# A change to a kernel

A Trainium2 kernel in raw Bass. Each change is traced through the code before it is run; then its result is given, and at the end why.

## The inputs

The reference program's inputs, by name, type and shape:

~~~text
L0_attn_x: float32 [8, 512, 128]
L0_attn_Wq: float32 [128, 128]
L0_attn_bq: float32 [128]
L0_attn_Wk: float32 [128, 128]
L0_attn_bk: float32 [128]
L0_attn_Wv: float32 [128, 128]
L0_attn_bv: float32 [128]
L0_attn_Wl: float32 [128, 128]
L0_attn_bl: float32 [128]
L0_attn_Wo: float32 [128, 128]
L0_attn_bo: float32 [128]
L0_ffn_w_router: float32 [128, 8]
L0_ffn_w1: float32 [8, 128, 512]
L0_ffn_b1: float32 [8, 512]
L0_ffn_w2: float32 [8, 512, 128]
L0_ffn_b2: float32 [8, 128]
L1_attn_W_in: float32 [128, 512]
L1_attn_W_conv: float32 [256, 1, 3]
L1_attn_W_xproj: float32 [256, 96]
L1_attn_W_dt: float32 [64, 256]
L1_attn_b_dt: float32 [256]
L1_attn_W_out: float32 [256, 128]
L1_attn_ln_g: float32 [256]
L1_attn_ln_b: float32 [256]
L1_ffn_router_w: float32 [128, 16]
L1_ffn_gate_w: float32 [16, 128, 64]
L1_ffn_up_w: float32 [16, 128, 64]
L1_ffn_down_w: float32 [16, 64, 128]
L1_ffn_shared_gate_w: float32 [128, 128]
L1_ffn_shared_up_w: float32 [128, 128]
L1_ffn_shared_down_w: float32 [128, 128]
~~~

## The kernel

This version passes the check below. Parts that the changes do not touch are left out, as marked.

~~~python
from contextlib import ExitStack
import concourse.bass as bass
from concourse import mybir
ALU = mybir.AluOpType
ACT = mybir.ActivationFunctionType
F32 = mybir.dt.float32
F32R = mybir.dt.float32r
BF16 = mybir.dt.bfloat16
I32 = mybir.dt.int32
U32 = mybir.dt.uint32
AX_X = mybir.AxisListType.X
P = 128
B, T, E = 8, 512, 128
TILES = T // P
NE0, HID = 8, 512
HC = HID // P
# ... lines 17 to 24 left out
V_B1, V_B2 = 0, 32
V_BQ, V_BK, V_BV, V_BL = 40, 41, 42, 43
V_BDT, V_G, V_B = 44, 46, 48
NVEC = 50
N_ROWS, N_WEIGHTS = 9, 26
HB = T // 2
NSUB = (2 * (B - 1) * T + NE0 * (HB - 1)) // HB
NBLK = (NSUB + 1) // 2
NSUB = 2 * NBLK
# ... lines 34 to 48 left out
def build(nc, a, out, phases=PHASES):
    nc.disable_value_cache = True
    with ExitStack() as ctx:
# ... lines 52 to 56 left out
        bank = [pair[i // 2][:, i % 2, :] for i in range(6)]
        bank += [ctx.enter_context(nc.psum_tensor(f"bank{i}", [P, 512], F32))[:, :] for i in (6, 7)]
        x_res = sb("x_res", [P, B * TILES, E])
        xnT = [sb(f"xnT{i}", [P, T]) for i in range(2)]
        xn = sb("xn", [P, TILES, E])
        staged = [sb(f"staged{i}", [P, 2, HID]) for i in range(2)]
# ... lines 63 to 71 left out
        vecs = sb("vecs", [P, NVEC])
# ... lines 73 to 113 left out
        both_d, w_dense = (sb(k, [P, TILES, NE0]) for k in ("both_d", "w_dense"))
        iota, row_no, row_pick = sb("iota", [P, NSUB]), sb("row_no", [NE0, 1]), sb("row_pick", [NE0, NE0])
        xs_rows = nc.dram_tensor("xs_rows", (DROWS, E), F32, kind="Internal").ap()
        w_keep = nc.dram_tensor("w_keep", (P, NE0 * 4 * HID), F32, kind="Internal").ap()
# ... lines 118 to 126 left out
        def view(rows, cols, dt=F32, until=None):
            mem["count"] += 1
            return (until or mem[mem["now"]]).enter_context(nc.sbuf_tensor(f"shared{mem['count']}", [rows, cols], dt))[:, :]
# ... lines 130 to 138 left out
        w_staged = [sem(f"w_staged{i}") for i in range(4)]
# ... lines 140 to 143 left out
        def x_of(b):
            return x_res[:, bass.ds(b * TILES, TILES), :]
# ... lines 146 to 191 left out
        def base(n):
            return B * sum(p != "moe0" for p in phases[:n])
        def updates(n):
# ... lines 195 to 201 stand in the diff
                eng.wait_ge(y_stored[k], 16 * per_st[k] * (occ + 1))
        def after_phases(eng, n):
            if n and phases[n - 1] == "moe0":
                occ = phases[:n - 1].count("moe0")
                if eng is nc.tensor:
                    eng.wait_ge(moe0_sems["dve_done"], moe0_total["dve"] * (occ + 1))
                elif eng is nc.gpsimd or eng is nc.sync:
                    y_wait(eng, occ)
            elif scanned(n):
                eng.wait_ge(ssm_tail["dm_ps"], B)
            elif n:
                eng.wait_ge(x_upd, updates(n))
# ... lines 214 to 221 left out
        def gather(g, occ, b, tiles=(0, TILES)):
# ... lines 223 to 234 left out
        def combine(v, occ, b):
# ... lines 236 to 238 left out
            for k in range(2):
                for i in range(TILES):
                    t = b * TILES + i
                    last = nc.vector.scalar_tensor_tensor(out=x_res[:, t, :], in0=g[:, 2 * i + k, :], scalar=w_tok[:, t, k:k + 1],
                                                          in1=x_res[:, t, :], op0=ALU.mult, op1=ALU.add)
                last.then_inc(x_mix, 1)
                v.wait_ge(x_mix, 2 * (B * occ + b) + k + 1)
        def combine_piece(v, occ, b, j):
# ... lines 247 to 254 left out
            done = nc.vector.scalar_tensor_tensor(out=x_res[:, t, :], in0=g[:, 2 * i + k, :], scalar=w_tok[:, t, k:k + 1],
                                                  in1=x_res[:, t, :], op0=ALU.mult, op1=ALU.add)
# ... lines 257 to 301 left out
        moe0_names = ("pe_step", "act_step", "dve_step", "pool_step", "dve_chain", "w_hi", "w_lo", "w_kept", "sent0", "sent1", "pads",
                      "x_ld0", "x_ld1", "x_ld2", "xT_ps", "up_ready", "act_done", "dve_done", "down_done", "yback", "w_taken")
# ... lines 304 to 307 left out
        PE_STEPS = ("T1 T2 R1 R2 T3 T4 R3 pos0 T5 R4 T6 R5 T7 R6 T0 R7 pos1 R0 pos2 bias".split(),
                    "T0 R0 T1 R1 T2 R2 pos0 T3 R3 T4 R4 T5 R5 pos1 T6 R6 pos2 T7 R7 pos3 bias".split())
        ACT_STEPS = ("xn1 xn2 c1 c2 xn3 l1 l2 xn4 c3 xn5 c4 l3 p0 xn6 c5 l4 xn7 c6 l5 xn0 c7 l6 c0 l7 p1 l0 p2 th bias".split(),
                     "xn0 c0 l0 xn1 c1 l1 xn2 c2 l2 p0 xn3 c3 l3 xn4 c4 l4 xn5 c5 l5 p1 xn6 c6 l6 od p2 xn7 c7 l7 p3 th bias".split())
# ... lines 312 to 318 left out
        def act_at(occ, name):
            return step_at(ACT_STEPS, occ, name)
# ... lines 321 to 332 left out
        def seq_stats(v, occ, b):
            chain = route_chain(v)
            for t in range(TILES * b, TILES * (b + 1)):
                last = nc.vector.bn_stats(st_all[:, t, :], x_res[:, t, :])
# ... lines 337 to 341 left out
        def seq_stats_a(v, occ, b):
            for t in range(TILES * b, TILES * (b + 1)):
                last = nc.vector.bn_stats(st_all[:, t, :], x_res[:, t, :])
# ... lines 345 to 363 left out
        def seq_xn(occ, b):
            nc.scalar.wait_ge(rs_["pool_step"], pool_at(occ, f"sh{b}"))
            for t in range(TILES * b, TILES * (b + 1)):
                last = nc.scalar.activation(xn_rows[occ][:, t, :], x_res[:, t, :], ACT.Identity, bias=sh_all[:, t:t + 1],
                                            scale=rs_all[:, t:t + 1])
            last.then_inc(rs_["act_step"], 1)
        def seq_xn_tile(occ, b, i):
# ... lines 371 to 374 left out
            if i == TILES - 1:
                done.then_inc(rs_["act_step"], 1)
        def seq_T(occ, b, to):
            nc.tensor.wait_ge(rs_["act_step"], act_at(occ, f"xn{b}"))
# ... lines 379 to 383 left out
        def seq_copy(occ, b, at):
# ... lines 385 to 388 left out
            nc.scalar.copy(turned(occ, b)[:], at[:]).then_inc(rs_["act_step"], 1)
        def seq_R(occ, b, to):
            nc.tensor.wait_ge(rs_["act_step"], act_at(occ, f"c{b}"))
# ... lines 392 to 394 left out
        def seq_logits(occ, b, at):
            nc.scalar.wait_ge(rs_["pe_step"], pe_at(occ, f"R{b}"))
            nc.scalar.copy(z_all[:, tiles_of(b), :], at[:, 0:TILES * NE0].rearrange("p (i e) -> p i e", e=NE0)).then_inc(rs_["act_step"], 1)
# ... lines 398 to 404 left out
        def group_copy(occ, G, at):
# ... lines 406 to 409 left out
            nc.scalar.copy(pos_g[:, 0:NE0 * (nt + 1)], at[:, 0:NE0 * (nt + 1)]).then_inc(rs_["act_step"], 1)
        def pick_a(v, occ, G):
# ... lines 412 to 416 left out
            v.wait_ge(rs_["act_step"], act_at(occ, f"l{b}"))
# ... lines 418 to 439 left out
        def pick_dense(v, occ):
# ... lines 441 to 445 left out
            v.wait_ge(rs_["act_step"], act_at(occ, "l0"))
# ... lines 447 to 459 left out
        def place_a(v, occ, G, half=None):
            ts, nt, b = group(occ, G)
            chain = route_chain(v)
            if half != 1:
                v.wait_ge(rs_["act_step"], act_at(occ, f"p{G}"))
# ... lines 465 to 482 left out
        def place_b(v, occ, G, half=None):
# ... lines 484 to 501 left out
        def place_c(v, occ, G, half=None):
# ... lines 503 to 517 left out
        def group_send(g, occ, G, part=0, parts=1, pace=None):
# ... lines 519 to 522 left out
            for i in range(n):
                t = ts.start + part * n + i
                for k in range(2):
                    if pace is not None:
# ... lines 527 to 529 left out
        def weights_act(occ):
            nc.scalar.wait_ge(rs_["dve_step"], dve_at(occ, "pk3" if occ else "pkd"))
            nc.scalar.activation(th_all[:], z_all[:], ACT.Tanh, scale=0.5).then_inc(rs_["act_step"], 1)
        def odds_dense_act(occ):
            nc.scalar.wait_ge(rs_["dve_step"], dve_at(occ, "pkd"))
            nc.scalar.activation(odds[:, 0:TILES, :], z_all[:, 0:TILES, :], ACT.Exp).then_inc(rs_["act_step"], 1)
        def sum_odds(v, occ):
            ts = slice(0, TILES)
            chain = route_chain(v)
            v.wait_ge(rs_["act_step"], act_at(occ, "od"))
# ... lines 540 to 542 left out
        def odds_start(v, occ, ts):
            chain = route_chain(v)
            v.wait_ge(rs_["act_step"], act_at(occ, "th"))
# ... lines 546 to 558 left out
        def weights_dense(v, occ):
            ts = slice(0, TILES)
            chain = sum_odds(v, occ) if occ else odds_of(v, occ, ts)
            chain(nc.vector.scalar_tensor_tensor(out=w_dense[:], in0=odds[:, ts, :], scalar=0.5, in1=both_d[:], op0=ALU.mult, op1=ALU.mult))
            chain(nc.vector.tensor_tensor(w_dense[:], w_dense[:], rd_all[:, ts].unsqueeze(2).to_broadcast([P, TILES, NE0]), ALU.mult))
# ... lines 564 to 577 left out
        def moe0_phase(n):
# ... lines 579 to 585 left out
            xh = [view(P, T, F32R)]
            w_up = [view(P, 2 * HID, F32R) for _ in range(2)]
            xb = [view(P, TILES * E) for _ in range(3)]
# ... lines 589 to 596 stand in the diff
            w_stage = [staged[0][:], staged[1][:]] + [view(P, 2 * HID).rearrange("p (k h) -> p k h", k=2) for _ in range(2)]
            zeros = view(P, TILES * E)
            onehot = view(NE0, NSUB)
            b_rows = view(NE0, (HC + 1) * P)
            new_part()
            RING, LAG, UNITS, D = 8, 6, HC * ALL, NE0
            X_LATE = occ == 0
            w_down = [view(P, 2 * HID, F32R) for _ in range(2)]
            xh.append(view(P, T, F32R))
            xl.append(view(P, T, F32R))
            yb = [view(P, T) for _ in range(2)]
            with ExitStack() as gone:
# ... lines 609 to 614 stand in the diff
            def vec_act():
                nc.scalar.wait_ge(vecs_ps, 1)
                nc.scalar.copy(vecs[:], bank[7][:, 0:NVEC]).then_inc(vecs_ready, 1)
            def biases():
                nc.tensor.wait_ge(s["dve_step"], dve_at(occ, "onehot"))
                nc.tensor.wait_ge(rows_loaded, 16 * (N_ROWS + 2 * (occ + 1)))
                for c in range(HC + 1):
                    last = nc.tensor.matmul(bank[6][:, c * NSUB:(c + 1) * NSUB], b_rows[:, c * P:(c + 1) * P], onehot[:], start=True, stop=True)
                last.then_inc(s["pe_step"], 1)
            def bias_act():
                nc.scalar.wait_ge(s["pe_step"], pe_at(occ, "bias"))
                nc.scalar.copy(bias_t, bank[6][:, 0:(HC + 1) * NSUB]).then_inc(s["act_step"], 1)
            def load0(e):
                if e > 3:
                    nc.sync.wait_ge(s["w_lo"], NE0 * occ + e - 3)
                nc.sync.dma_start(w_stage[e % 4][:, 0, :], a["L0_ffn_w1"][e]).then_inc(w_staged[e % 4], 16)
                nc.sync.dma_start(w_stage[e % 4][:, 1, :].rearrange("p (c o) -> p c o", o=E),
                                  a["L0_ffn_w2"][e].rearrange("(c p) o -> p c o", p=P)).then_inc(w_staged[e % 4], 16)
            def in_pairs(m):
                return m.rearrange("p k (c h) -> p k c h", c=2)
            def w_hi_act(e):
                nc.scalar.wait_ge(w_staged[e % 4], 32 * (occ * NE0 // 4 + e // 4 + 1))
                nc.scalar.copy(w_parts[:, e, :, :, 0, :], in_pairs(w_stage[e % 4])).then_inc(s["w_hi"], 1)
            def w_lo_dve(v, e):
                v.wait_ge(s["w_hi"], NE0 * occ + e + 1)
                nc.vector.tensor_tensor(w_parts[:, e, :, :, 1, :], in_pairs(w_stage[e % 4]), w_parts[:, e, :, :, 0, :], ALU.subtract).then_inc(s["w_lo"], 1)
# ... lines 641 to 652 stand in the diff
                chain(nc.vector.tensor_reduce(row_no[:], row_pick[:], AX_X, ALU.add))
                nc.vector.tensor_copy(expert_t, ex_all[0:1, :]).then_inc(s["dve_step"], 1)
                nc.vector.tensor_scalar(onehot[:], ex_all[0:NE0, :], row_no[:], None, ALU.is_equal).then_inc(s["dve_step"], 1)
# ... lines 656 to 659 left out
            PREPS = NBLK + 1
            per_ld = [len(range(k, NBLK, 3)) for k in range(3)]
# ... lines 662 to 664 left out
            for i in range(ALL):
# ... lines 666 to 669 left out
                for c in range(HC):
                    if 0 < i < D and c == 1:
                        act_order["hh", i - 1, HC - 1] = len(act_order) + 1
# ... lines 673 to 675 left out
                    if (i, c) == (D - 1, HC - 1):
# ... lines 677 to 691 left out
            moe0_total["dve"] = len(dve_order)
            moe0_total["last_xl"] = dve_order["xl", NBLK]
            moe0_total["back"] = ALL
# ... lines 695 to 697 left out
                return len(dve_order) * occ + dve_order[what]
            U0 = UNITS * occ
            def xT_dense():
# ... lines 701 to 706 stand in the diff
                nc.tensor.wait_ge(s["dve_done"], dve_no("xl", prep(i) - 1))
                if i == D:
                    nc.tensor.wait_ge(s["act_step"], act_at(occ, "bias"))
# ... lines 710 to 720 left out
            def xh_act(i):
                q = prep(i)
                nc.scalar.wait_ge(s["xT_ps"], PREPS * occ + q + 1)
                if q > 1:
                    nc.scalar.wait_ge(s["up_ready"], U0 + HC * (i - 1))
                nc.scalar.copy(xh[q % 2][:], bank[6][:]).then_inc(s["act_done"], 1)
            def xl_dve(v, i):
                q = prep(i)
                v.wait_ge(s["act_done"], act_no("xh", q))
                nc.vector.tensor_tensor(xl[q % 2][:], bank[6][:], xh[q % 2][:], ALU.subtract).then_inc(s["dve_done"], 1)
# ... lines 731 to 749 left out
            def kv_turn_act():
                nc.scalar.wait_ge(kv_ps, 1)
                nc.scalar.copy(w_turned[:, 2 * P:3 * P], vecs[:, V_BV:V_BV + 1].to_broadcast([P, P]))
                nc.scalar.copy(w_turned[:, 0:2 * P], bank[6][:, 0:2 * P]).then_inc(kv_turned, 1)
            def kv_pe():
# ... lines 755 to 760 left out
                nc.tensor.matmul(bank[6][:, 3 * P:3 * P + 1], wl_p[:], vecs[:, V_BK:V_BK + 1], start=True, stop=True).then_inc(kv_ps, 1)
            def kv_dve(v):
# ... lines 763 to 766 left out
                nc.vector.tensor_tensor(vecs[:, V_BL:V_BL + 1], bank[6][:, 3 * P:3 * P + 1], vecs[:, V_BL:V_BL + 1], ALU.add).then_inc(kv_ready, 1)
            def hi_lo(out_bank, w, m, x_hi, x_lo, start, stop):
                at = m // 2 * HID + m % 2 * P
                w_hi, w_lo = w[:, at:at + P], w[:, at + 2 * P:at + 3 * P]
                nc.tensor.matmul(out_bank, w_hi, x_hi, start=start, stop=False)
                nc.tensor.matmul(out_bank, w_hi, x_lo, start=False, stop=False)
                return nc.tensor.matmul(out_bank, w_lo, x_hi, start=False, stop=stop)
            def up_loaded(h, k):
                return 64 * (occ + 1) + 16 * (NBLK * occ + h // 2 + 1)
            def sub(i, c):
                return 2 * (i - D) + c // 2
            def up0(i, c):
                u = HC * i + c
                if c == 0:
                    nc.tensor.wait_ge(s["dve_done"], dve_no("xl", prep(i)))
                    if dense(i) and occ:
                        nc.tensor.wait_ge(w_staged[i % 4], 32 * (3 + i // 4) + 16 * NBLK)
                    elif dense(i):
                        nc.tensor.wait_ge(s["w_lo"], i + 1)
                if not dense(i):
                    h, k = sub(i, c), c % 2
                    nc.tensor.wait_ge(w_staged[2 * (h % 2) + k], up_loaded(h, k))
                if u > 3:
                    nc.tensor.wait_ge(s["act_done"], act_no("gelu", (u - 4) // HC, c))
                q = prep(i) % 2
                if not dense(i):
                    w, at = w_up[sub(i, c) % 2], slice(c // 2 * HB, (c // 2 + 1) * HB)
                    for k in range(2):
                        m = 2 * (c % 2) + k
                        last = hi_lo(bank[u % 4][:, k * HB:(k + 1) * HB], w, m,
# ... lines 797 to 803 stand in the diff
                nc.tensor.wait_ge(s["dve_done"], dve_no("hl", i, c))
                if c == 0 and i > 1:
                    nc.tensor.wait_ge(s["act_done"], act_no("y", i - 2))
                if not dense(i):
# ... lines 808 to 810 left out
                    for k in range(2):
                        m, of = 2 * (c % 2) + k, slice(k * HB, (k + 1) * HB)
                        last = hi_lo(bank[4 + i % 2][:, at], w, m,
# ... lines 814 to 820 stand in the diff
                u = HC * i + c
                nc.scalar.wait_ge(s["up_ready"], U0 + u + 1)
# ... lines 823 to 829 stand in the diff
                    at, col = slice(k * HB, (k + 1) * HB), (2 * (c % 2) + k) * NSUB + sub(i, c)
                    last = nc.scalar.activation(hid[u % RING][:, at], bank[u % 4][:, at], ACT.Gelu_apprx_tanh, bias=bias_t[:, col:col + 1])
                last.then_inc(s["act_done"], 1)
            def hh_act(i, c):
                u = HC * i + c
                nc.scalar.wait_ge(s["act_done"], act_no("gelu", i, c))
                nc.scalar.copy(hh[u % RING][:], hid[u % RING][:]).then_inc(s["act_done"], 1)
            def hl_dve(v, i, c):
                u = HC * i + c
                if c < 2 or dense(i):
                    v.wait_ge(s["act_done"], act_no("hh", i, c))
                else:
                    v.wait_ge(s["act_done"], act_no("gelu", i, c))
# ... lines 843 to 845 left out
            def y_act(i):
                nc.scalar.wait_ge(s["down_done"], U0 + HC * (i + 1))
# ... lines 848 to 854 stand in the diff
                    last = nc.scalar.activation(yT[i % 2][:, at], bank[4 + i % 2][:, at], ACT.Identity, bias=bias_t[:, col:col + 1])
                last.then_inc(s["act_done"], 1)
            def back_pe(i):
                nc.tensor.wait_ge(s["act_done"], act_no("y", i))
                if i:
                    nc.tensor.wait_ge(s["dve_done"], dve_no("y", i - 1))
                for k in range(TILES):
                    last = nc.tensor.transpose(bank[7][:, k * P:(k + 1) * P], yT[i % 2][:, k * P:(k + 1) * P], ident[:])
                last.then_inc(s["yback"], 1)
            def y_dve(v, i):
                v.wait_ge(s["yback"], ALL * occ + i + 1)
                if dense(i):
# ... lines 867 to 873 stand in the diff
                j = i - D
                if j > 1:
                    v.wait_ge(y_stored[j % 2], 16 * (per_st[j % 2] * occ + j // 2))
                nc.vector.tensor_copy(yb[j % 2][:], bank[7][:]).then_inc(s["dve_done"], 1)
            def dense_done(v):
# ... lines 879 to 917 stand in the diff
            FIRST_ADDS = [divmod(HC * (ALL - 3) + 1 + k, HC) for k in range(2 * TILES)]
            LOW_AT = ((0, 2), (0, 3), (2, 1), (4, 0), (4, 3), (5, 3))
            def tensor(t):
                after_phases(t, n)
                f = base(n + 1)
                if occ == 0:
# ... lines 924 to 929 left out
                    t.wait_ge(s["act_step"], act_at(occ, "c1"))
                    seq_T(occ, 3, bank[0])
                    for k in range(3, B):
                        t.wait_ge(s["act_step"], act_at(occ, f"c{ORDER[0][k - 2]}"))
                        seq_T(occ, ORDER[0][k], bank[k % 2])
                        t.wait_ge(s["act_step"], act_at(occ, f"l{ORDER[0][k - 3]}"))
# ... lines 936 to 938 left out
                    xT_dense()
                    group_pos(occ, 1, bank[5])
                    t.wait_ge(s["act_step"], act_at(occ, "l6"))
# ... lines 942 to 949 stand in the diff
                    for c in range(HC):
                        u = HC * i + c
                        up0(i, c)
                        if u >= LAG:
                            down0((u - LAG) // HC, (u - LAG) % HC)
# ... lines 955 to 965 left out
                        if occ and (i, c) == (ROUTER, 1):
                            nc.tensor.wait_ge(s["dve_done"], dve_no("xl", prep(i + 1)))
                            next_parts["router_pe"](0, bank[6])
# ... lines 969 to 972 left out
                for u in range(UNITS - LAG, UNITS):
                    down0(u // HC, u % HC)
                for i in (ALL - 3, ALL - 2, ALL - 1):
                    back_pe(i)
            def scalar(c_):
                f = base(n + 1)
                if occ == 0:
                    xn_, copy_, logits_ = (lambda k: seq_xn(occ, ORDER[0][k])), (lambda k: seq_copy(occ, ORDER[0][k], bank[k % 2])), \
# ... lines 981 to 1002 left out
                    xh_act(0)
                    logits_(7)
                    vec_act()
                    w_hi_act(1)
# ... lines 1007 to 1015 stand in the diff
                        xh_act(i + 1)
                    for c in range(HC):
                        if 0 < i < D and c == 1:
                            hh_act(i - 1, HC - 1)
# ... lines 1020 to 1022 left out
                        if (i, c) == (D - 1, HC - 1):
# ... lines 1024 to 1037 left out
                        if occ and (i, c) == (ROUTER, 3):
                            next_parts["router_act"](0)
                    if X_LATE and i + 1 == D:
                        xh_act(D)
                if occ:
                    c_.wait_ge(w_loaded, 16 * N_WEIGHTS)
                    c_.wait_ge(s["up_ready"], UNITS * (occ + 1))
                    next_parts["hi"](0)
                y_act(ALL - 2)
                if occ:
                    next_parts["hi"](1)
                y_act(ALL - 1)
            def vector(v):
                after_phases(v, n)
                f = base(n + 1)
                if occ == 0:
# ... lines 1054 to 1061 left out
                    for G in range(2):
# ... lines 1063 to 1067 left out
                        place_b(v, occ, G)
                        if G:
                            xl_dve(v, 0)
# ... lines 1071 to 1078 stand in the diff
                    for c in range(HC):
                        hl_dve(v, i, c)
                        route_last_dve(v, i, c)
# ... lines 1082 to 1092 left out
                        if occ and (i, c) == (ROUTER, 1):
                            router = next_parts["router_a"](v, 0, bank[6])
                        if occ and (i, c) == (ROUTER, 3):
                            next_parts["router_b1"](router)
                        if occ and (i, c) == (ROUTER + 1, 1):
                            next_parts["router_b2"](router)
                        if occ and (i, c) == (ROUTER + 1, 3):
                            next_parts["router_c1"](v, 0, router)
                        if occ and (i, c) == (ROUTER + 2, 1):
                            next_parts["router_c2"](v, 0, router)
# ... lines 1103 to 1108 left out
                    if X_LATE and i + 1 == D:
                        xl_dve(v, D)
                norm_a(v, f + 1, 1)
                if occ:
                    next_parts["lo"](v, 0)
# ... lines 1114 to 1122 left out
            def take_up(q_, h, k, at):
                if h > 1:
                    q_.wait_ge(s["up_ready"], U0 + HC * D + 2 * (h - 2) + k + 1)
                q_.dma_start(w_up[h % 2][:, k * HID:(k + 1) * HID].bitcast(F32),
                             w_all[:, bass.ds(at * (4 * HID) + k * HID, HID)].bitcast(F32)).then_inc(w_staged[2 * (h % 2) + k], 16)
            def take_down(g, j, ex_):
                if j > 1:
                    g.wait_ge(s["down_done"], U0 + HC * D + 2 * (j - 1))
                nc.gpsimd.tensor_copy(w_down[j % 2], w_all[:, bass.ds(ex_ * (4 * HID) + 2 * HID, 2 * HID)]).then_inc(s["w_taken"], 1)
            def routed(g, what):
                if what is not None:
                    g.wait_ge(s["act_step"], act_at(occ, what))
# ... lines 1135 to 1138 left out
            def gpsimd(g):
                after_phases(g, n)
# ... lines 1141 to 1146 left out
                    group_send(g, occ, 1, pace=lambda k, m: after_start(g, k))
                    group_send(g, occ, 2)
                else:
# ... lines 1150 to 1155 stand in the diff
                    if j == 2 * (NORM - 3 - D) and occ == 0:
                        g.wait_ge(w_loaded, 16 * N_WEIGHTS)
                        for w, w_p in ((wq, wq_p), (wl, wl_p)):
# ... lines 1159 to 1166 left out
                if occ == 0:
                    early_parts["pool"](g)
            def sync(q_):
# ... lines 1170 to 1197 stand in the diff
                    return m.rearrange("p (h m) -> p h m", h=2)
                def x_load(i):
                    if i > 2:
                        q_.wait_ge(s["xT_ps"], PREPS * occ + i - 1)
                    q_.dma_start(halves(xb[i % 3]), rows(xs_rows, i)).then_inc(s[f"x_ld{i % 3}"], 16)
                def expert(h):
                    return nc.sync.value_load(expert_t[0:1, h:h + 1], min_val=0, max_val=NE0 - 1)
                def store(i):
                    if occ == 0 and i == NBLK - 3:
                        early_parts["saves"]()
                    if occ == 0 and i == NBLK - 2:
                        early_parts["loads"]()
                    q_.wait_ge(s["dve_done"], dve_no("y", D + i))
# ... lines 1211 to 1223 stand in the diff
                        take_up(q_, 2 * t + 2, 0, at)
                    if t + 3 < NBLK:
                        x_load(t + 3)
                    if t > 3:
                        store(t - 4)
                    if t + 1 < NBLK:
                        take_up(q_, 2 * t + 2, 1, at)
                        at = expert(2 * t + 3)
                        take_up(q_, 2 * t + 3, 0, at)
                        take_up(q_, 2 * t + 3, 1, at)
            return {"tensor": tensor, "scalar": scalar, "vector": vector, "gpsimd": gpsimd, "sync": sync, "zeros": zeros}
        def moe1_phase(n):
# ... lines 1236 to 1251 left out
            if not gate_parts:
                gate_parts.extend(view(P, 2 * IT * P, F32R, ctx).rearrange("p (k j m) -> p k j m", k=2, j=IT) for _ in range(2))
            gh, gl = gate_parts
# ... lines 1255 to 1342 left out
            def hi_lo(out_bank, w_hi, w_lo, x_hi, x_lo, start, stop):
                nc.tensor.matmul(out_bank, w_hi, x_hi, start=start, stop=False)
                nc.tensor.matmul(out_bank, w_hi, x_lo, start=False, stop=False)
                return nc.tensor.matmul(out_bank, w_lo, x_hi, start=False, stop=stop)
            def xh_act(b):
                nc.scalar.wait_ge(xnT_ready, f0 + b + 1)
                nc.scalar.copy(xh[b % 2][:], xnT[b % 2][:]).then_inc(s["xh_ready"], 1)
            def xl_dve(v, b):
                v.wait_ge(s["xh_ready"], b + 1)
                nc.vector.tensor_tensor(xl[b % 2][:], xnT[b % 2][:], xh[b % 2][:], ALU.subtract).then_inc(s["xl_ready"], 1)
# ... lines 1353 to 1358 left out
            def xn_act(f, b):
                nc.scalar.wait_ge(shift_ready, shift0 + f - f0 - c0 - 1)
                nc.scalar.wait_ge(xnT_ps, f)
                for i in range(TILES):
                    last = nc.scalar.activation(xn[:, i, :], x_of(b)[:, i, :], ACT.Identity, bias=shift[:, i:i + 1],
# ... lines 1364 to 1442 left out
            def tensor(t):
                after_phases(t, n)
                t.wait_ge(w_loaded, 16 * N_WEIGHTS)
                if scanned(n):
                    norm_pe(f0 + c0)
                    t.wait_ge(ssm_tail["x_gate"], B)
# ... lines 1449 to 1485 left out
            def scalar(c):
                after_phases(c, n)
                c.wait_ge(w_loaded, 16 * N_WEIGHTS)
                if mixed(n):
                    c.wait_ge(moe0_sems["yback"], moe0_total["back"] * (occ0 + 1))
# ... lines 1491 to 1601 left out
        def attn_phase(n):
# ... lines 1603 to 1692 left out
            def biased_act(c, b, at):
# ... lines 1694 to 1696 left out
                nc.scalar.activation(raw[c], bank[at][:], ACT.Identity, bias=vecs[:, col:col + 1]).then_inc(s[c + "_sb"], 1)
# ... lines 1698 to 1742 left out
            def weights_taken(eng):
                eng.wait_ge(moe0_sems["w_taken"], NSUB * (occ0 + 1))
                for k in range(4):
                    eng.wait_ge(w_staged[k], (64 + 16 * NBLK) * (occ0 + 1))
            def early_pe(i, c):
                nc.tensor.wait_ge(kv_ready, 3)
                if (i, c) == (ALL - 2, 2):
                    nc.tensor.wait_ge(moe0_sems["dve_done"], moe0_total["last_xl"] + moe0_total["dve"] * occ0)
# ... lines 1751 to 1781 left out
            def first_pe():
                norm_to(f0 + 1, bank[5])
                for m in range(LAG):
                    max_pe(0, m)
                    if m == 1:
                        nc.tensor.wait_ge(moe0_sems["dve_done"], moe0_total["dve"] * (occ0 + 1))
# ... lines 1788 to 1900 left out
            def turn_free(*turn):
# ... lines 1902 to 1915 left out
                else:
                    nc.tensor.wait_ge(rs_["act_step"], act_at(routes, {"T": "c", "R": "l", "pos": "p"}[what] + str(b)))
# ... lines 1918 to 2155 left out
            def between_dve(v, b, st, j, first_):
                g, kt = st // TILES, st % TILES
                at = 2 * st + j
                routed = routes is not None and not first_
# ... lines 2160 to 2214 left out
            def pool_b(b, par, first_, last_):
                g = nc.gpsimd
                sends = routes is not None and b in (4, 5)
# ... lines 2218 to 2231 left out
                if routes is not None and b:
# ... lines 2233 to 2250 left out
                if last_ and routes is not None:
# ... lines 2252 to 2254 left out
            def tensor(t):
# ... lines 2256 to 2259 left out
                nc.tensor.wait_ge(xnT_ready, f0 + AHEAD)
                for b in range(B):
                    pe_b(b, b % 2, b == 0, b == B - 1)
# ... lines 2263 to 2268 stand in the diff
                z_pe(B - 1)
                if phases[n + 1] != "moe0":
                    norm_pe(f0 + B)
            def scalar(c):
                after_phases(c, n)
# ... lines 2274 to 2280 left out
            def vector(v):
                after_phases(v, n)
# ... lines 2283 to 2287 left out
                if routes is not None:
# ... lines 2289 to 2305 left out
        def ssm_phase(n):
# ... lines 2307 to 2312 left out
            ssm_tail.update(dm_ps=s["dm_ps"], x_gate=s["x_gate"])
# ... lines 2314 to 2355 left out
            def w_bar_pe():
# ... lines 2357 to 2359 left out
                for c in range(DC):
                    last = nc.tensor.matmul(bank[5][0:B, DTR:DTR + 1], neg_mean, vecs[:, V_BDT + c:V_BDT + c + 1], start=(c == 0), stop=(c == DC - 1))
# ... lines 2362 to 2449 left out
            def abs_act(b):
# ... lines 2451 to 2461 left out
                for c in range(DC):
                    nc.scalar.activation(e_all[:, b, c, :], bank[2 * (b % 3) + c][:], ACT.Abs,
                                         bias=vecs[:, V_BDT + c:V_BDT + c + 1]).then_inc(s["abs_act"], 1)
# ... lines 2465 to 2467 left out
            def ln_act(b):
                nc.scalar.wait_ge(s["e_sb"], b + 1)
                nc.scalar.activation(e_all[:, b, :, :], e_all[:, b, :, :], ACT.Ln, bias=1.0).then_inc(s["ln"], 1)
# ... lines 2471 to 2592 left out
            def scalar(c):
# ... lines 2594 to 2624 left out
                nc.scalar.activation(decay8, bank[7][0:B, :], ACT.Exp, scale=-1.0, bias=bias8).then_inc(s["decay"], 1)
# ... lines 2626 to 2697 left out
        def _(q):
            half = B * TILES // 2
            q.dma_start(x_res[:, TILES:half, :], xv[:, TILES:half, :]).then_inc(x_first, 16)
            q.dma_start(wr0[:], a["L0_ffn_w_router"]).then_inc(x_first, 16)
            q.dma_start(x_res[:, half:, :], xv[:, half:, :]).then_inc(x_rest, 16)
            q.dma_start(x_res[:, 0:TILES, :], xv[:, 0:TILES, :]).then_inc(x_rest, 16)
            q.wait_ge(moe0_sems["pads"], 1)
            q.dma_start(xs_rows.rearrange("(n p k) e -> p n (k e)", p=P, k=TILES),
                        plan[0]["zeros"].unsqueeze(1).to_broadcast([P, NBLK, TILES * E])).then_inc(moe0_sems["pads"], 16)
# ... lines 2707 to 2777 left out
~~~

## The check

Each version is built for the chip and then run in the instruction-level simulator with its race detector on. The run must end, and the outputs must be finite and agree with the reference within bounds. A version can fail by a data race, a semaphore race, a deadlock, NaN or inf, wrong values, a read of memory that it has not written, or a refusal by the build. The simulator fills memory that was never written with NaN and refuses most reads of bytes that still belong to an earlier tile.

## Change 1, to the kernel above

~~~diff
--- before.py
+++ after.py
@@ -195,7 +195,7 @@
             return B * sum(p not in ("moe0", "ssm") for p in phases[:n])
         def scanned(n):
             return n > 0 and phases[n - 1] == "ssm"
-        ssm_tail, gate_parts, moe0_total, next_parts = {}, [], {}, {}
+        ssm_tail, gate_parts, moe0_total, next_parts, dense_open = {}, [], {}, {}, {}
         per_st = [len(range(k, NBLK, 2)) for k in range(2)]
         def y_wait(eng, occ):
             for k in range(2):
@@ -589,8 +589,9 @@
             xl = [view(P, T, F32R)]
             view(P, P)
             yT = [view(P, T) for _ in range(2)]
-            w_all = view(P, NE0 * 4 * HID, F32R)
-            w_parts = w_all.rearrange("p (e k c l h) -> p e k c l h", e=NE0, k=2, c=2, l=2)
+            if occ == 0:
+                w_all = view(P, NE0 * 4 * HID, F32R)
+                w_parts = w_all.rearrange("p (e k c l h) -> p e k c l h", e=NE0, k=2, c=2, l=2)
             expert_t = view(1, NSUB, I32)
             bias_t = view(P, (HC + 1) * NSUB)
             new_part()
@@ -609,6 +610,10 @@
                 hid = [view(P, T, F32, gone) for _ in range(RING)]
             hl = [view(P, T, F32R) for _ in range(RING)]
             hh = [view(P, T, F32R) for _ in range(RING)]
+            if occ:
+                w_all = view(P, NE0 * 4 * HID, F32R)
+            def of_dense(i):
+                return NE0 - 1 - i if occ else i
             def vec_pe():
                 nc.tensor.wait_ge(rows_loaded, 16 * (N_ROWS + 2))
                 nc.tensor.transpose(bank[7][:, 0:NVEC], vec_rows[:], ident[0:NVEC, 0:NVEC]).then_inc(vecs_ps, 1)
@@ -641,12 +646,13 @@
             def keep0(e):
                 cols = slice(e * 4 * HID, (e + 1) * 4 * HID)
                 nc.sync.dma_start(w_keep[:, cols], w_all[:, cols].bitcast(F32)).then_inc(s["w_kept"], 16)
-            def reload0(e):
-                if e > 3:
-                    nc.sync.wait_ge(w_staged[e % 4], 32 * 3 + 16 * NBLK)
+            def reload0(i):
+                if i > 3:
+                    nc.sync.wait_ge(w_staged[i % 4], 32 * 3 + 16 * NBLK)
+                e = of_dense(i)
                 for k in range(2):
                     cols = slice(e * 4 * HID + k * 2 * HID, e * 4 * HID + (k + 1) * 2 * HID)
-                    nc.sync.dma_start(w_all[:, cols].bitcast(F32), w_keep[:, cols]).then_inc(w_staged[e % 4], 16)
+                    nc.sync.dma_start(w_all[:, cols].bitcast(F32), w_keep[:, cols]).then_inc(w_staged[i % 4], 16)
             def tables_dve(v):
                 chain = route_chain(v)
                 chain(nc.vector.tensor_tensor(row_pick[:], ident[0:NE0, 0:NE0], iota[0:NE0, 0:NE0], ALU.mult))
@@ -701,6 +707,8 @@
                 for k in range(TILES):
                     last = nc.tensor.transpose(bank[6][:, k * P:(k + 1) * P], xn_rows[occ][:, k, :], ident[:])
                 last.then_inc(s["xT_ps"], 1)
+            if occ:
+                dense_open["xT"] = xT_dense
             def xT_pe(i):
                 j = i - D
                 nc.tensor.wait_ge(s[f"x_ld{j % 3}"], 16 * (per_ld[j % 3] * occ + j // 3 + 1))
@@ -797,7 +805,8 @@
                                      xh[q][:, at], xl[q][:, at], True, True)
                     last.then_inc(s["up_ready"], 1)
                     return
-                w = w_all[:, i * 4 * HID:i * 4 * HID + 2 * HID]
+                e = of_dense(i)
+                w = w_all[:, e * 4 * HID:e * 4 * HID + 2 * HID]
                 hi_lo(bank[u % 4][:], w, c, xh[q][:], xl[q][:], True, True).then_inc(s["up_ready"], 1)
             def down0(i, c):
                 u = HC * i + c
@@ -814,7 +823,8 @@
                                      hh[u % RING][:, of], hl[u % RING][:, of], m == 0, m == HC - 1)
                     last.then_inc(s["down_done"], 1)
                     return
-                w = w_all[:, i * 4 * HID + 2 * HID:(i + 1) * 4 * HID]
+                e = of_dense(i)
+                w = w_all[:, e * 4 * HID + 2 * HID:(e + 1) * 4 * HID]
                 hi_lo(bank[4 + i % 2][:], w, c, hh[u % RING][:], hl[u % RING][:], c == 0,
                       c == HC - 1).then_inc(s["down_done"], 1)
             def gelu0(i, c):
@@ -823,7 +833,7 @@
                 if u >= RING:
                     nc.scalar.wait_ge(s["down_done"], U0 + u + 1 - RING)
                 if dense(i):
-                    bias = vecs[:, V_B1 + HC * i + c:V_B1 + HC * i + c + 1]
+                    bias = vecs[:, V_B1 + HC * of_dense(i) + c:V_B1 + HC * of_dense(i) + c + 1]
                     nc.scalar.activation(hid[u % RING][:], bank[u % 4][:], ACT.Gelu_apprx_tanh, bias=bias).then_inc(s["act_done"], 1)
                     return
                 for k in range(2):
@@ -848,7 +858,7 @@
                 if i > 1:
                     nc.scalar.wait_ge(s["yback"], ALL * occ + i - 1)
                 if dense(i):
-                    nc.scalar.activation(yT[i % 2][:], bank[4 + i % 2][:], ACT.Identity, bias=vecs[:, V_B2 + i:V_B2 + i + 1]).then_inc(s["act_done"], 1)
+                    nc.scalar.activation(yT[i % 2][:], bank[4 + i % 2][:], ACT.Identity, bias=vecs[:, V_B2 + of_dense(i):V_B2 + of_dense(i) + 1]).then_inc(s["act_done"], 1)
                     return
                 for k in range(2):
                     at, col = slice(k * HB, (k + 1) * HB), HC * NSUB + 2 * (i - D) + k
@@ -867,7 +877,7 @@
                     if i:
                         v.wait_ge(s["dve_done"], dve_no("y", i - 1))
                     for k in range(TILES):
-                        last = nc.vector.scalar_tensor_tensor(out=x_res[:, k, :], in0=bank[7][:, k * P:(k + 1) * P], scalar=w_dense[:, k, i:i + 1],
+                        last = nc.vector.scalar_tensor_tensor(out=x_res[:, k, :], in0=bank[7][:, k * P:(k + 1) * P], scalar=w_dense[:, k, of_dense(i):of_dense(i) + 1],
                                                               in1=x_res[:, k, :], op0=ALU.mult, op1=ALU.add)
                     last.then_inc(s["dve_done"], 1)
                     return
@@ -879,39 +889,41 @@
                 v.wait_ge(s["dve_done"], dve_no("y", D - 1))
                 nc.vector.nop(nofuse=True).then_inc(x_mix, 2)
             def route_last_pe(i, c):
-                if occ and (i, c) == (0, 1):
+                if occ and (i, c) == (2, 0):
                     t_ = nc.tensor
                     t_.wait_ge(s["dve_done"], dve_no("xl", 0))
                     seq_T(occ, B - 1, bank[6])
-                if occ and (i, c) == (0, 3):
+                if occ and (i, c) == (2, 2):
                     seq_R(occ, B - 1, bank[6])
-                if (i, c) == ((2, 1) if occ else (2, 3)):
+                if (i, c) == ((4, 0) if occ else (2, 3)):
                     group_pos(occ, groups - 1, bank[6])
             def route_last_act(i, c):
-                if occ and (i, c) == (0, 1):
+                if occ and (i, c) == (1, 1):
+                    seq_xn(occ, B - 1)
+                if occ and (i, c) == (2, 0):
                     seq_copy(occ, B - 1, bank[6])
-                if occ and (i, c) == (0, 3):
+                if occ and (i, c) == (2, 2):
                     seq_logits(occ, B - 1, bank[6])
-                if (i, c) == ((2, 1) if occ else (2, 3)):
+                if (i, c) == ((4, 0) if occ else (2, 3)):
                     group_copy(occ, groups - 1, bank[6])
-                if (i, c) == (3, 0):
+                if (i, c) == ((4, 2) if occ else (3, 0)):
                     weights_act(occ)
             def route_last_dve(v, i, c):
                 if occ and (i, c) == (0, 2):
                     place_c(v, occ, groups - 2)
-                if (i, c) == ((1, 1) if occ else (1, 2)):
+                if (i, c) == ((3, 0) if occ else (1, 2)):
                     pick_a(v, occ, groups - 1)
                     pick_b(v, occ, groups - 1)
                 if not occ and (i, c) == (1, 3):
                     pick_dense(v, occ)
-                if (i, c) == ((2, 2) if occ else (2, 3)):
+                if (i, c) == ((4, 1) if occ else (2, 3)):
                     place_a(v, occ, groups - 1)
                     place_b(v, occ, groups - 1)
                 if not occ and (i, c) == (3, 1):
                     weights_dense(v, occ)
-                if (i, c) == (4, 2):
+                if (i, c) == ((4, 3) if occ else (4, 2)):
                     place_c(v, occ, groups - 1)
-                if (i, c) == (5, 0):
+                if (i, c) == ((5, 1) if occ else (5, 0)):
                     tables_dve(v)
             BIAS_AT = 6
             WEIGHTS_AT = ((D + 1, 3), (D + 2, 2), (D + 3, 1))
@@ -942,8 +954,6 @@
                     seq_R(occ, 0, bank[3])
                     vec_pe()
                     t.wait_ge(s["act_step"], act_at(occ, "l0"))
-                else:
-                    xT_dense()
                 for i in range(ALL):
                     if D < i + 1 < ALL or i + 1 == D and not X_LATE:
                         xT_pe(i + 1)
@@ -1007,9 +1017,8 @@
                     w_hi_act(2)
                     w_hi_act(3)
                 else:
+                    xh_act(0)
                     after_phases(c_, n)
-                    xh_act(0)
-                    seq_xn(occ, B - 1)
                 c_.wait_ge(vecs_ready, 1)
                 for i in range(ALL):
                     if D < i + 1 < ALL or i + 1 == D and not X_LATE:
@@ -1071,8 +1080,8 @@
                         place_c(v, occ, G)
                     w_lo_dve(v, 1)
                 else:
+                    xl_dve(v, 0)
                     seq_stats(v, occ, B - 1)
-                    xl_dve(v, 0)
                 for i in range(ALL):
                     if D < i + 1 < ALL or i + 1 == D and not X_LATE:
                         xl_dve(v, i + 1)
@@ -1150,6 +1159,7 @@
                     seq_root(g, occ, B - 1)
                     group_send(g, occ, 2)
                     group_send(g, occ, 3)
+                g.wait_ge(s["act_step"], act_at(occ, "bias"))
                 g.wait_ge(s["x_ld0"], 16 * (per_ld[0] * occ + 1))
                 for j in range(NSUB):
                     take_down(g, j, nc.gpsimd.value_load(expert_t[0:1, j:j + 1], min_val=0, max_val=NE0 - 1))
@@ -1170,28 +1180,23 @@
                 if occ == 0:
                     load0(0)
                     load0(1)
-                after_phases(q_, n)
                 if occ:
                     q_.wait_ge(s["w_kept"], 16 * NE0)
                     reload0(0)
+                    reload0(1)
+                after_phases(q_, n)
+                if occ:
+                    reload0(2)
                 q_.dma_start(b_rows[:, 0:HC * P], a["L0_ffn_b1"]).then_inc(rows_loaded, 16)
                 q_.dma_start(b_rows[:, HC * P:], a["L0_ffn_b2"]).then_inc(rows_loaded, 16)
                 if occ:
-                    for e in range(1, NE0):
-                        reload0(e)
+                    for i in range(3, NE0):
+                        reload0(i)
                 else:
                     for e in range(2, NE0):
                         load0(e)
                 if n == 0:
                     load_weights(q_)
-                if occ:
-                    for k in range(4):
-                        q_.wait_ge(w_staged[k], 32 * 4 + 16 * NBLK)
-                else:
-                    q_.wait_ge(s["w_lo"], NE0)
-                q_.wait_ge(s["act_step"], act_at(occ, "bias"))
-                q_.wait_ge(s["sent0"], 16 * 4 * TILES * (occ + 1))
-                q_.wait_ge(s["sent1"], 16 * 2 * (B - 3) * TILES * (occ + 1))
                 def rows(v, i):
                     return v[i * T:(i + 1) * T, :].rearrange("(h p k) e -> p h (k e)", h=2, k=TILES // 2)
                 def halves(m):
@@ -1211,13 +1216,28 @@
                     q_.dma_start(rows(ys_rows, i), halves(yb[i % 2])).then_inc(y_stored[i % 2], 16)
                     if occ == 0 and 2 < i < 3 + NE0:
                         keep0(i - 3)
-                x_load(0)
-                for h in range(2):
+                def first_ups(h):
                     at = expert(h)
                     for k in range(2):
                         take_up(q_, h, k, at)
-                x_load(1)
-                x_load(2)
+                def all_sent():
+                    q_.wait_ge(s["sent1"], 16 * 2 * (B - 3) * TILES * (occ + 1))
+                    for i in range(3):
+                        x_load(i)
+                if occ:
+                    q_.wait_ge(s["sent0"], 16 * 4 * TILES * (occ + 1))
+                    all_sent()
+                    for k in range(4):
+                        q_.wait_ge(w_staged[k], 32 * 4 + 16 * NBLK)
+                    q_.wait_ge(s["act_step"], act_at(occ, "bias"))
+                    first_ups(0)
+                else:
+                    q_.wait_ge(s["w_lo"], NE0)
+                    q_.wait_ge(s["act_step"], act_at(occ, "bias"))
+                    q_.wait_ge(s["sent0"], 16 * 4 * TILES * (occ + 1))
+                    first_ups(0)
+                    all_sent()
+                first_ups(1)
                 for t in range(NBLK + 4):
                     if t + 1 < NBLK:
                         at = expert(2 * t + 2)
@@ -2263,6 +2283,8 @@
                 av_pe(B - 1, 1, STEPS - 1)
                 turn_free("o", B - 1, GB - 1)
                 o_pe(B - 1, GB - 1)
+                if routes is not None:
+                    dense_open["xT"]()
                 turn_free("ot", B - 1)
                 ot_pe(B - 1)
                 turn_free("z", B - 1)
~~~

### Trace

1. The hunks in order.
 - `dense_open` is a new dict.
 - `w_all` (128 x 16384 float32r, 64 KiB a partition) stays put for occ 0. For occ 1 it is allocated after `hh`. `of_dense(i)` is `7 - i` in occ 1.
 - `reload0(i)` loads expert `of_dense(i)` and increments `w_staged[i % 4]`.
 - `dense_open["xT"] = xT_dense`: four transposes into bank 6.
 - `up0`, `down0`, `gelu0`, `y_act` and `y_dve` index weights, biases and `w_dense` by `of_dense(i)`.
 - The `route_last_*` tables shift for occ 1.
 - `xT_dense()` leaves the PE stream of this phase; `xh_act(0)` moves ahead of `after_phases` on ACT; `seq_xn` moves to (1,1); `xl_dve(v, 0)` moves ahead of `seq_stats`.
 - Pool gains a wait on act_step "bias".
 - Sync issues two reloads before `after_phases`, and in occ 1 issues `x_load(0..2)` before the `w_staged` and bias waits.
 - Attention's PE calls `dense_open["xT"]()`.

2. Reversed experts. For i = 0, 3, 7 the expert is 7, 4, 0. `reload0(0)` fills columns 14336..16383 and `up0(0, c)` reads from 7*2048 = 14336. `down0` reads 15360..16383. `gelu0` uses `V_B1 + 28 + c`, `y_act` uses `V_B2 + 7`, and `y_dve` uses `w_dense[:, k, 7:8]`. All agree. `w_parts` does not exist in occ 1, but its printed users serve the occ 0 load path. The indexing closes.

3. Counts on `w_staged`. NSUB starts at (7168 + 2040) // 256 = 35, so NBLK = 18 and NSUB = 36. After occ 0 each `w_staged[k]` holds 64 + 16*18 = 352. `up0(0)` waits 32*3 + 288 = 384, which is 352 + 32. `up0(7)` waits 32*4 + 288 = 416. `reload0(7)` first waits 384 on `w_staged[3]`, so `reload0(3)` has landed. Could the early `reload0(0)` share a semaphore with a `take_up` still in flight? `store(17)` on sync waits for the y of the last block, and PE reached that through the `w_staged` waits of its ups. All 352 are therefore in before the reload. This closes.

4. Routing order in occ 1. ACT_STEPS[1] ends "p2 xn7 c7 l7 p3 th bias". ACT now issues xn7 at (1,1), c7 at (2,0), l7 at (2,2), p3 at (4,0) and th at (4,2), with bias at 6. PE issues T7 (2,0), R7 (2,2), pos3 (4,0), then bias. Both match their lists. Bank 6 passes from xl 0 (`t_.wait_ge(s["dve_done"], dve_no("xl", 0))`) to T7, then c7, R7, l7. DVE's `pick_a` at (3,0) waits l7.

5. Can these waits form a cycle? DVE starts with `xl_dve(v, 0)`, which needs `xh_act(0)`, which needs `xT_ps` from attention's PE. Next `seq_stats` feeds Pool's `seq_root`, which feeds xn7 at ACT (1,1). PE needs xn7 only at (2,0). `place_a` at DVE (4,1) needs p3 at ACT (4,0), which needs pos3 at PE (4,0), which needs the pick at DVE (3,0). Each wait looks back, so no cycle appears.

6. The transposes in attention. `xT_dense` goes straight to its loop over `xn_rows[occ]`. T0 of occ 1 precedes R0 and the rest in the PE list and waits xn0, so the source is written. Whether an attention reader still holds bank 6, and whether `xh[0]` or the upper 16 KiB of `w_all` overlies live attention memory, depends on left-out lines; no verdict rests on them.

7. Sync's removed waits. Formerly the three waits on weights, bias and sends all preceded `x_load(0)`. Anyone who waited `x_ld0` thereby inherited "all of `w_all` has landed", "`expert_t` is ready" and "rows sent". In occ 1 the order is now sent0, then `all_sent()` with `x_load(0..2)`, and only then `q_.wait_ge(w_staged[k], 32 * 4 + 16 * NBLK)`. `x_ld0` therefore inherits only the sends. Sync's own `take_up` still follows both waits and is safe.

8. Who used the inheritance? Pool: `g.wait_ge(s["x_ld0"], ...)`, then `value_load(expert_t...)` and `tensor_copy(w_down[j % 2], w_all[... ex_ * (4 * HID) + 2 * HID ...])`. The new bias wait restores `expert_t`. Does it also restore the weights? The last reload, `reload0(7)`, writes expert 0, columns 0..2047, and raises `w_staged[3]` to 416. The printed waiters for 416 on `w_staged[3]` are `up0(7, 0)` on PE and sync after `all_sent`.

9. Where does bias lie against `up0(7, 0)`? In occ 1 `X_LATE` is false, so at i = 7 PE first runs `xT_pe(8)`, which holds `nc.tensor.wait_ge(s["act_step"], act_at(occ, "bias"))`. PE must have issued `biases()` before that point, or it would wait for itself. `bias_act` thus follows work of iteration 6 (`BIAS_AT = 6`) and is complete before `up0(7, 0)` waits for 416. It can cover reloads up to 6 but not 7. For j = 0 and 1, `take_down` has no `down_done` wait either.

10. Does the queue order rescue it? `reload0(7)` is issued on sync before `x_load(0)`. The Trainium skill's DMA page says two DMAs through one queue are not ordered and that the ordering to rely on is the completion semaphore. It also says the increment is strongly ordered behind earlier writes of that same SDMA engine. With all 16 engines on both transfers, that makes a real stale read unlikely. It is a property of engine spread, not a wait on the reload's semaphore. By time the reload is also long done: it needs only `reload0(3)`, while x_ld0 needs the sends after `place_b` at (4,1). Wrong values are therefore improbable, yet Pool's read has no semaphore path from that write.

11. Does the read touch expert 0? It does if `expert_t` names expert 0 in an early sub-block. The code that fills `ex_all` is left out, but sub-blocks grouped in ascending expert order would put expert 0 at j = 0. In occ 0 the order is weights, bias, sent0, `first_ups(0)`, then `x_load`, so Pool there still inherits `w_lo >= NE0`.

12. Weighing. Indices, counts and routing order close. The certain gap is Pool's `take_down(0)` in the second moe0 phase, which reads `w_all` with no semaphore path from `reload0(7)`. The bank 6 and early-memory questions remain unseen and would also show as a race. Forecast: a data race on `w_all` is reported, unless the detector counts the order of DMAs on one queue as completion order.

Verdict before the run: it fails with a data race (chance of passing: 36 in 100).

### Result

The version passed the check.

## Why change 1 passed

A near version failed with a data race:

~~~text
RaceCondition: Single-core race (core 0)
READ(shared92) without proper synchronization with prior op WRITE(shared92) which is DVE instruction #1171, but this READ is only synchronized with DVE instructions through #1152.
Prior Instruction I-11664 : DVE TensorCopy wait:S[moe0_dve_chain]>=312 out=[dt.int32@shared92_set:[[36, 1], [1, 36]]] in=[dt.float32@ex_all_set:[[36, 1], [1, 36]]]  update:S[moe0_dve_step]++1
Current Instruction I-4885 :  PL TensorLoad wait:S[moe0_x_ld0]>=112 out=[R[Pool_tmp_load_shared92_4884]] in=[dt.int32@shared92_set:[[36, 1], [1, 1]]] 
~~~

From that version to this one:

~~~diff
--- before.py
+++ after.py
@@ -1160,4 +1160,5 @@
                     group_send(g, occ, 2)
                     group_send(g, occ, 3)
+                g.wait_ge(s["act_step"], act_at(occ, "bias"))
                 g.wait_ge(s["x_ld0"], 16 * (per_ld[0] * occ + 1))
                 for j in range(NSUB):
~~~

The easiest place to break was Pool's read of `expert_t`. Sync used to wait for `act_at(occ, "bias")` before `x_load(0)`, so Pool's `x_ld0` wait covered the table too. In the second moe0 phase, `all_sent()` now issues the loads before that wait.

The near version lacked only `g.wait_ge(s["act_step"], act_at(occ, "bias"))` on Pool. Its message names a TensorLoad of a 36-entry int32 tensor after `moe0_x_ld0>=112`, that is 16 * (6 + 1), against the DVE copy that fills it. NSUB is 36, so this is `expert_t`, and the load is `value_load`.

The added wait closes it in code: `tables_dve` copies `expert_t`, then raises `onehot`; `biases` waits for `onehot`; `bias_act` waits for `biases` and raises "bias".

The weights of `take_down` are a separate matter. From j = 2, `down_done` covers every dense expert. For j = 0 and 1, `reload0(7)` precedes `x_load(0)` on sync. The Trainium skill's DMA page says an increment lands only after every earlier write of that SDMA engine. Both transfers have 128 partitions outermost, so both use 16 engines, and 112 implies the reload landed. Which path the detector credited is not shown.

On a chip. No chip run of this version is shown, and a pass in the simulator leaves that open.

The trace in hindsight. Step 10 went wrong. It cited the strongly ordered increment and the 16 engines, then set them aside as "a property of engine spread, not a wait on the reload's semaphore". Pool does wait for a full count, on a later transfer over the same 16 engines. The page's warning that one queue does not order two DMAs concerns a second DMA's own reads and writes, which may come before an earlier write lands, and not its strongly ordered increment; its counterexample is a later transfer with k = 1. The partition counts of `reload0` and `halves(xb[i % 3])` would have settled this. Step 7's "`x_ld0` therefore inherits only the sends" was too narrow for the same reason.

Step 12 then called the gap "certain", although step 10 had found a stale read unlikely and step 11 had left expert 0 open. Step 9 rightly limited the missing wait to j = 0 and 1: from j = 2, `down_done` passes through `up0(7, 0)`.

Step 8 did see that "the new bias wait restores `expert_t`", the real cause of the near failure. The counts NSUB 36, 352 and 416 recount correctly.

To carry over. When a load moves ahead of waits on its issuing queue, list what each waiter on that load's semaphore had inherited, and restore each item that it still needs and nothing else covers. For an earlier DMA on that queue, check whether both transfers use the same SDMA engines before calling it unordered with the load's full count; the transfers' own writes stay unordered.
